# A change to a kernel

A Trainium2 kernel in raw Bass. Each change is traced through the code before it is run; then its result is given, and at the end why.

## The inputs

From the reference program:

~~~python
kernel_name = 'mk_dlrm_tower_d1_rec_r8_8b07ad'
~~~

The reference program's inputs, by name, type and shape:

~~~text
dense_ctx: float32 [2048, 16]
ids: int32 [2048, 39]
tbl_0: float32 [12500, 16]
tbl_1: float32 [1250, 16]
tbl_2: float32 [125000, 16]
tbl_3: float32 [1000, 16]
tbl_4: float32 [125000, 16]
tbl_5: float32 [12500, 16]
tbl_6: float32 [12500, 16]
tbl_7: float32 [1250, 16]
tbl_8: float32 [1250, 16]
tbl_9: float32 [1000, 16]
tbl_10: float32 [1000, 16]
tbl_11: float32 [1000, 16]
tbl_12: float32 [1000, 16]
tbl_13: float32 [1250, 16]
tbl_14: float32 [1250, 16]
tbl_15: float32 [1000, 16]
tbl_16: float32 [125000, 16]
tbl_17: float32 [12500, 16]
tbl_18: float32 [1250, 16]
tbl_19: float32 [1250, 16]
tbl_20: float32 [12500, 16]
tbl_21: float32 [125000, 16]
tbl_22: float32 [125000, 16]
tbl_23: float32 [1000, 16]
tbl_24: float32 [1250, 16]
tbl_25: float32 [1000, 16]
tbl_26: float32 [1000, 16]
tbl_27: float32 [1000, 16]
tbl_28: float32 [1000, 16]
tbl_29: float32 [12500, 16]
tbl_30: float32 [12500, 16]
tbl_31: float32 [1000, 16]
tbl_32: float32 [1000, 16]
tbl_33: float32 [12500, 16]
tbl_34: float32 [125000, 16]
tbl_35: float32 [125000, 16]
tbl_36: float32 [1250, 16]
tbl_37: float32 [1000, 16]
tbl_38: float32 [125000, 16]
W_top1: float32 [272, 512]
b_top1: float32 [512]
W_top2: float32 [512, 256]
b_top2: float32 [256]
W_top3: float32 [256, 1]
L0_rec_w0: float32 [39, 39, 128]
L0_rec_w1: float32 [39, 64, 128]
L0_rec_w2: float32 [39, 64, 128]
L0_rec_b0: float32 [128]
L0_rec_b1: float32 [128]
L0_rec_b2: float32 [128]
~~~

## The kernel

This version passes the check below. Parts that the changes do not touch are left out, as marked.

~~~python
import concourse.bass as bass
from concourse import mybir
from contextlib import ExitStack
F32 = mybir.dt.float32
I32 = mybir.dt.int32
F32R = mybir.dt.float32r
ALU = mybir.AluOpType
ACT = mybir.ActivationFunctionType
AXIS = mybir.AxisListType
B, F, D, P = 2048, 39, 16, 128
S = 128
HALF = S // 2
GROUPS = B // P
CHUNKS = 4
CB = P // CHUNKS
N = CB * D
DIAG = 3
T0 = 7
R0 = DIAG * F
R0_LAST = 2 * F
TX = 20
WRAP = 20
COLS = B * D
QUAD = 4
RING = 4
SL0, SLX = -(-T0 // QUAD), TX // QUAD
SLC = SL0 + 2 * SLX
L0_FIRST = range(0, T0, QUAD)
FIRST_TILE = (0, 4, 16, 8, 12)
SPLITS = {0: [(0, 0, 2)],
          1: [(0, 0, 2), (1, 0, 2), (2, 0, 2), (2, 3, 1), (3, 0, 2), (4, 0, 2)],
          2: [(0, 0, 2), (1, 0, 2), (2, 0, 2), (2, 3, 1), (3, 0, 2), (4, 0, 2)]}
EARLY = {1: 4, 2: 4}
SPLITS_C = sum(len(SPLITS[n]) for n in SPLITS)
GATHERS_AHEAD = 30
GATHERS_AT = [range(30, F), range(0, 10), range(10, 20), range(20, 30)]
PAIR_RING = 2
PAIRS = {n: sum(m == 2 for _, _, m in SPLITS[n]) for n in SPLITS}
assert CHUNKS * sum(PAIRS.values()) % PAIR_RING == 0
SPLIT_TILES = {n: [(FIRST_TILE if n else L0_FIRST)[k] + at + i
                   for k, at, m in SPLITS[n] for i in range(m) if m == 2] for n in SPLITS}
PLAIN_TILES = {n: [t for t in range(TX - 1 if n else T0) if t not in SPLIT_TILES[n]] for n in SPLITS}
W_ORDER = (1, 2, 0)
W_SPLITS = {n: len(SPLIT_TILES[n]) + (n > 0) for n in SPLITS}
X0_DIAG_DMAS, X0_PAIRS_DMAS, ST_DMAS = 2 * DIAG, 3, 4
RAW_DMAS, WEIGHT_DMAS, TOP_DMAS = 2, 3, 10
H1, H2, DENSE = 512, 256, 16
DENSE_ROWS = 2 * 32 + DENSE
BT2, WT3 = 3 + H1 // P, 3 + (H1 + H2) // P
COLUMNS = WT3 + H2 // P
NB = 512
assert CB < NB < B and len(SPLITS[0]) == 1
def top_order():
    steps = []
    for n in range(B // NB + 1):
        if n < B // NB:
            steps += [("h1", n, m) for m in range(H1 // P)]
        if n > 0:
            steps += [("h2", n - 1, m) for m in range(H2 // P)] + [("y", n - 1, 0)]
    return steps
TOP_ORDER = top_order()
TOP_STEPS = len(TOP_ORDER)
def last_h1(n):
    return TOP_ORDER.index(("h1", n, H1 // P - 1)) + 1
def build(nc, tables, ids, dense_t, w0f, w0s, w1, w2, small, wt1, wt1c, wt2, out):
    xt = nc.dram_tensor("x0_transposed", [F + WRAP, COLS], F32, kind="Internal").ap()
    sums = nc.dram_tensor("sums", [2, P, B], F32, kind="Internal").ap()
    ctx = ExitStack()
    with ctx:
        def sb(name, shape, dt=F32):
            return ctx.enter_context(nc.sbuf_tensor(name, shape, dt))
        def ps(name):
            return ctx.enter_context(nc.psum_tensor(name, [P, N], F32))
        def sem(name):
            return ctx.enter_context(nc.semaphore(name))
        x0_pairs = [sb(f"x0_pairs{i}", [P, TX, N]) for i in range(2)]
        x0_diag = sb("x0_diag", [P, T0 + 1, N])
        prod = sb("prod", [P, RING, QUAD, N])
        pair_hi = sb("pair_hi", [P, PAIR_RING, 2, N], F32R)
        pair_lo = sb("pair_lo", [P, PAIR_RING, 2, N], F32R)
        half_parts = sb("half_parts", [P, N], F32R)
# ... lines 82 to 87 left out
        w_plain = [sb(f"w{n}_plain", [P, len(PLAIN_TILES[n]), S]) for n in SPLITS]
        w_hi = [sb(f"w{n}_hi", [P, W_SPLITS[n], S], F32R) for n in SPLITS]
        w_lo = [sb(f"w{n}_lo", [P, W_SPLITS[n], S], F32R) for n in SPLITS]
# ... lines 91 to 93 left out
        def early_part(first, tiles):
            return x0_pairs[1][:, first:first + 4, :].rearrange("p a n -> p (a n)")[:, 0:tiles * S]
        w0_raw, w0_swapped = early_part(0, T0)[0:R0], early_part(4, T0)[0:R0]
        w_raw = [w0_raw[:, 0:W_SPLITS[0] * S], early_part(8, W_SPLITS[1]), early_part(12, W_SPLITS[2])]
        def top_part(first, n):
            return x0_pairs[0][:, first:first + n, :].rearrange("p a n -> p (a n)")
# ... lines 100 to 107 left out
        dense_parts = pair_hi[0:DENSE_ROWS].rearrange("p a b n -> p (a b n)")
# ... lines 109 to 112 left out
        xk1, xk2 = ps("xk1"), ps("xk2")
# ... lines 114 to 125 left out
        gathered = sem("gathered")
# ... lines 127 to 129 left out
        x0_diag_in = sem("x0_diag_in")
        x0_pairs_in = [sem(f"x0_pairs_in{i}") for i in range(2)]
        prod_ready = sem("prod_ready")
        hi_ready = sem("hi_ready")
        lo_ready = [sem("lo0_ready"), sem("lo1_ready"), sem("lo2_ready")]
        slot_free = sem("slot_free")
        xk_ready = [sem("xk1_ready"), sem("xk2_ready")]
        direct01_ready = sem("direct01_ready")
# ... lines 138 to 148 left out
        def low_part(engine, layer, pos, at, n, pair):
            held, rows = prod[:, pos % RING], P if layer else R0
            if n == 1:
                engine.tensor_tensor(half_parts[HALF:P], held[HALF:P, at, :],
                                     half_parts[HALF:P].bitcast(F32),
                                     ALU.subtract).then_inc(lo_ready[layer], 1)
            else:
                engine.tensor_tensor(pair_lo[0:rows, pair % PAIR_RING], held[0:rows, at:at + 2, :],
                                     pair_hi[0:rows, pair % PAIR_RING].bitcast(F32),
                                     ALU.subtract).then_inc(lo_ready[layer], 1)
        def diag_band(engine, chunk, i):
            rows = slice(i * F, (i + 1) * F)
            shifted = bass.AP(tensor=chunk.tensor, offset=chunk[i:i + F].offset,
                              ap=[[COLS, F], [DIAG * COLS, T0], [1, N]])
            engine.dma_start(x0_diag[rows, 0:T0, :], shifted).then_inc(x0_diag_in, 16)
            engine.dma_start(x0_diag[rows, T0, :], chunk[0:F]).then_inc(x0_diag_in, 16)
        def pairs_half(engine, chunk, c, half):
            src = chunk[half:half + F - 1].rearrange("(t two) n -> t two n", two=2)[:, 0, :]
            engine.dma_start(x0_pairs[c % 2][half * HALF:(half + 1) * HALF, 0:TX - 1, :],
                             src.partition_broadcast(HALF)).then_inc(x0_pairs_in[c % 2], 16)
# ... lines 169 to 183 left out
            def ahead(value):
                return value if isinstance(value, int) else sp.snap(value)
            def store_group(bt):
                first = ahead(bt * (P * D))
                sp.wait_ge(stage_ready, 2 * (bt + 1))
                cols = xt[:, bass.ds(first, P * D)].rearrange(
                    "f (c e n) -> f c e n", c=CHUNKS, e=2)
                for half in range(2):
                    src = stage[half:2 * F:2].rearrange("p c d b -> p c (d b)")
                    sp.dma_start(cols[0:F, :, half, :], src).then_inc(xt_stored, 16)
                    sp.dma_start(cols[F:F + WRAP, :, half, :], src[0:WRAP]).then_inc(xt_stored, 16)
# ... lines 195 to 215 left out
            def store_window(which, bt):
                window, stored = ((window01, window01_stored), (window2, window2_stored))[which]
                cols = sums[which, :, bass.ds(ahead(bt * P), P)]
                sp.dma_start(cols, window).then_inc(stored, 16)
# ... lines 220 to 238 left out
            def group(bt, last):
                for c in range(CHUNKS):
                    if c == 0:
                        sp.wait_ge(summed01, bt * CHUNKS + 1)
                        store_window(0, bt)
                    if c == 1:
                        sp.wait_ge(summed2, bt * CHUNKS + 2)
                        store_window(1, bt)
                    if c == 2 and not last:
                        store_group(bt + 1)
                    if c < CHUNKS - 1:
                        load_chunk(bt, c + 1)
                    elif not last:
                        load_chunk(bt + 1, 0)
                    else:
                        load_top()
# ... lines 255 to 262 left out
        def _(pool):
            nc.gpsimd.memset(ident[:], 0.0).then_inc(ident_zero, 1)
            pool.wait_ge(ident_zero, 1)
            nc.gpsimd.affine_select(out=ident[:], in_=ident[:], compare_op=ALU.not_equal, fill=1.0,
                                    base=0, pattern=[[-1, P]], channel_multiplier=1
                                    ).then_inc(ident_ready, 1)
            def load_indices(bt):
                pool.dma_start(idx[:], ids[bass.ds(bt * P, P), :]).then_inc(idx_in, 16)
            def start_group(bt, first):
                pool.wait_ge(idx_in, 16 * (bt + 1))
                if not first:
                    pool.wait_ge(turned_ready, 2 * bt)
                    pool.sem_inc(waits_held, 1)
            def gather(fields):
                for f in fields:
                    nc.gpsimd.indirect_dma_start(
                        out=emb[:, f * D:(f + 1) * D], out_offset=None, in_=tables[f],
                        in_offset=bass.IndirectOffsetOnAxis(ap=idx[:, f:f + 1], axis=0),
                    ).then_inc(gathered, 16)
            def group(bt, fields_at):
                pair = PAIRS[0]
                fields_done = 0 if isinstance(bt, int) and bt == GROUPS - 1 else GATHERS_AHEAD
                for c in range(CHUNKS):
                    chunk = bt * CHUNKS + c
                    pool.wait_ge(gathered, 16 * ((bt + 1) * F + fields_done))
                    fields = fields_at[c]
                    if fields and fields[0] == 0:
                        pool.sem_inc(waits_held, 1)
                        load_indices(bt + 2)
                    pair, pos = pair + PAIRS[1], SL0 + c * SLC + SLX
                    split = len(SPLITS[0]) + chunk * SPLITS_C + len(SPLITS[1])
                    if not (isinstance(bt, int) and bt == GROUPS - 1 and c == CHUNKS - 1):
                        pair, pos, split = pair + PAIRS[0], pos + SL0, split + len(SPLITS[0])
                    for i, (k, at, n) in enumerate(SPLITS[2]):
                        pool.wait_ge(hi_ready, split + i + 1)
                        if i > 0:
                            pool.wait_ge(lo_ready[2], chunk * len(SPLITS[2]) + i)
                        low_part(nc.gpsimd, 2, pos + k, at, n, pair)
                        pair += n == 2
                    if fields and fields[0] == 0:
                        start_group(bt + 2, False)
                    gather(fields)
                    fields_done += len(fields)
            load_indices(0)
            start_group(0, True)
            gather(range(F))
            pool.wait_ge(gathered, 16 * F)
            load_indices(1)
            start_group(1, False)
            gather(range(0, GATHERS_AHEAD))
            with pool.Fori(0, GROUPS - 2) as bt:
                group(bt, GATHERS_AT)
            group(GROUPS - 2, GATHERS_AT[:1] + [[]] * (CHUNKS - 1))
            group(GROUPS - 1, [[]] * CHUNKS)
        @block.vector
        def _(dve):
# ... lines 319 to 333 left out
            def product(slot, pos, a, xk):
                rows, n = a.shape[0], a.shape[1]
                dve.wait_ge(slot_free, slot + 1)
                nc.vector.tensor_tensor(prod[0:rows, pos % RING, 0:n, :], a,
                                        xk.unsqueeze(1).broadcast_to([rows, n, N]),
                                        ALU.mult).then_inc(prod_ready, 1)
            def products(steps, split, pair, next_chunk):
                late = []
                for n, k, copies, xk, slot, pos in steps:
                    if n == k == 0:
                        dve.wait_ge(x0_diag_in, 16 * X0_DIAG_DMAS * (next_chunk + 1))
                    first, rows, tiles = (FIRST_TILE[k], P, TX) if n else (L0_FIRST[k], R0, T0)
                    product(slot, pos, copies[0:rows, first:min(first + QUAD, tiles), :], xk[0:rows])
                    if (n, k) != (1, 1):
                        for item in late:
                            split, pair = subtract(item, split, pair)
                        late = []
                    late += [(n, pos, at, m) for at_slot, at, m in SPLITS[n] if at_slot == k]
                for item in late:
                    split, pair = subtract(item, split, pair)
            def subtract(item, split, pair):
                n, pos, at, m = item
                dve.wait_ge(hi_ready, split + 1)
                low_part(nc.vector, n, pos, at, m, pair)
                return split + 1, pair + (m == 2)
            def sum01(bt, c):
                dve.wait_ge(direct01_ready, 2 * (bt * CHUNKS + c) + 2)
                if c == 0:
                    dve.wait_ge(window01_stored, 16 * (bt + 1))
                nc.vector.tensor_reduce(window01[:, c * CB:(c + 1) * CB],
                                        direct01[:].rearrange("p (d b) -> p b d", b=CB),
                                        AXIS.X, ALU.add).then_inc(summed01, 1)
            def sum2(bt, c):
                dve.wait_ge(direct2_ready, bt * CHUNKS + c + 1)
                if c == 1:
                    dve.wait_ge(window2_stored, 16 * (bt + 1))
                at = (c + CHUNKS - 1) % CHUNKS * CB
                nc.vector.tensor_reduce(window2[:, at:at + CB],
                                        z[2][:].rearrange("p (d b) -> p b d", b=CB),
                                        AXIS.X, ALU.add).then_inc(summed2, 1)
            def layer(n, copies, xk, slot, pos):
                return [(n, k, copies, xk, slot + k, pos + k) for k in range(SLX if n else SL0)]
            products(layer(0, x0_diag, x0_diag[:, T0, :], 0, 0), 0, 0, 0)
            nc.vector.memset(z[2][:], 0.0).then_inc(summed2, 1)
            def group(bt, last):
                pair = PAIRS[0]
                for c in range(CHUNKS):
                    chunk = bt * CHUNKS + c
                    slot, pos = SL0 + chunk * SLC, SL0 + c * SLC
                    split = len(SPLITS[0]) + chunk * SPLITS_C
                    copies = x0_pairs[c % 2]
                    dve.wait_ge(x0_pairs_in[c % 2],
                                16 * X0_PAIRS_DMAS * (bt * (CHUNKS // 2) + c // 2 + 1))
                    dve.wait_ge(xk_ready[0], chunk + 1)
                    steps = layer(1, copies, xk1, slot, pos)
                    pair_after = pair + PAIRS[1]
                    if not (last and c == CHUNKS - 1):
                        steps += layer(0, x0_diag, x0_diag[:, T0, :], slot + SLX, pos + SLX)
                        pair_after += PAIRS[0]
                    products(steps, split, pair, chunk + 1)
                    slot, pos = slot + len(steps), pos + len(steps)
                    sum2(bt, c)
                    dve.wait_ge(xk_ready[1], chunk + 1)
                    for k in range(SLX):
                        product(slot + k, pos + k, copies[:, FIRST_TILE[k]:FIRST_TILE[k] + QUAD, :],
                                xk2[:])
                        if k == 1:
                            sum01(bt, c)
                    pair = pair_after + PAIRS[2]
# ... lines 403 to 418 left out
        def _(act):
            def fill_stage(bt):
                if not (isinstance(bt, int) and bt == 0):
                    act.wait_ge(xt_stored, 16 * ST_DMAS * bt)
                for q in range(2):
                    act.wait_ge(turned_ready, 2 * bt + q + 1)
                    nc.scalar.copy(stage[0:2 * F, :, 4 * q:4 * q + 4, :].rearrange("p c d b -> p d c b"),
                                   turned[q][0:2 * F].rearrange("p (d c b) -> p d c b", d=4, c=CHUNKS)
                                   ).then_inc(stage_ready, 1)
            def round_splits(splits, rows, slot, pos, pair, held_by):
                for k, at, n in splits:
                    act.wait_ge(prod_ready, slot + k + 1)
                    held = prod[0:rows, (pos + k) % RING]
                    if n == 1:
                        nc.scalar.copy(half_parts[:], held[:, at, :]).then_inc(hi_ready, 1)
                    else:
                        act.wait_ge(slot_free, RING + held_by[-PAIR_RING] + 1)
                        nc.scalar.copy(pair_hi[0:rows, pair % PAIR_RING], held[:, at:at + 2, :]
                                       ).then_inc(hi_ready, 1)
                        held_by.append(slot + k)
                        pair += 1
                return pair
            def hand_on(layer, xk, b, slots):
                act.wait_ge(slot_free, RING + slots)
                nc.scalar.activation(xk[0:HALF], z[layer][0:HALF], ACT.Relu, bias=b[0:HALF])
                nc.scalar.activation(xk[HALF:P], z[layer][0:HALF], ACT.Relu, bias=b[0:HALF]
                                     ).then_inc(xk_ready[layer], 1)
            def chunk_columns(bt, c):
                first = bt * (P * D) + c * N
                return xt[:, bass.ds(first if isinstance(bt, int) else act.snap(first), N)]
            def load_last_band(bt, c):
                if c == 0:
                    act.wait_ge(xt_stored, 16 * ST_DMAS * (bt + 1))
                act.wait_ge(summed2, bt * CHUNKS + c)
                diag_band(nc.scalar, chunk_columns(bt, c), DIAG - 1)
            def load_second_half(bt, c):
                if c == 0:
                    act.wait_ge(xt_stored, 16 * ST_DMAS * (bt + 1))
                pairs_half(nc.scalar, chunk_columns(bt, c), c, 1)
            def direct_0():
                nc.scalar.activation(direct01[HALF:P], z[0][HALF:P], ACT.Relu, bias=b0_sb[HALF:P]
                                     ).then_inc(direct01_ready, 1)
            def direct_2(chunk, slots):
                act.wait_ge(slot_free, RING + slots)
                act.wait_ge(summed2, chunk + 1)
                nc.scalar.activation(z[2][:], z[2][:], ACT.Relu, bias=b2_sb
                                     ).then_inc(direct2_ready, 1)
# ... lines 466 to 479 left out
            (k, at, n), = SPLITS[0]
            act.wait_ge(prod_ready, k + 1)
            nc.scalar.copy(pair_hi[0:R0, 0], prod[0:R0, k, at:at + n, :]).then_inc(hi_ready, 1)
            hand_on(0, xk1, b0_sb, SL0)
            direct_0()
            load_last_band(0, 1)
            def group(bt, last):
                pair = PAIRS[0]
                before = SL0 + bt * CHUNKS * SLC
                held_by = [before - SLX + k for k, _, n in SPLITS[2] if n == 2]
                for c in range(CHUNKS):
                    chunk = bt * CHUNKS + c
                    slot, pos = SL0 + chunk * SLC, SL0 + c * SLC
                    pair = round_splits(SPLITS[1][:1], P, slot, pos, pair, held_by)
                    if c < CHUNKS - 1:
                        load_second_half(bt, c + 1)
                    elif not last:
                        load_second_half(bt + 1, 0)
                    pair = round_splits(SPLITS[1][1:EARLY[1]], P, slot, pos, pair, held_by)
                    direct_2(chunk, slot)
                    pair = round_splits(SPLITS[1][EARLY[1]:], P, slot, pos, pair, held_by)
                    slot, pos = slot + SLX, pos + SLX
                    if not (last and c == CHUNKS - 1):
                        pair = round_splits(SPLITS[0], R0, slot, pos, pair, held_by)
                    hand_on(1, xk2, b1_sb, slot)
                    nc.scalar.activation(direct01[0:HALF], z[1][HALF:P], ACT.Relu, bias=b1_sb[HALF:P]
                                         ).then_inc(direct01_ready, 1)
                    if c == 1 and not last:
                        fill_stage(bt + 1)
                    if last and c == CHUNKS - 1:
                        round_splits(SPLITS[2], P, slot, pos, pair, held_by)
                    else:
                        slot, pos = slot + SL0, pos + SL0
                        pair = round_splits(SPLITS[2][:EARLY[2]], P, slot, pos, pair, held_by)
                        hand_on(0, xk1, b0_sb, slot)
                        act.wait_ge(summed01, chunk + 2)
                        direct_0()
                        pair = round_splits(SPLITS[2][EARLY[2]:], P, slot, pos, pair, held_by)
                        if c + 2 < CHUNKS:
                            load_last_band(bt, c + 2)
                        elif not last:
                            load_last_band(bt + 1, c + 2 - CHUNKS)
# ... lines 522 to 544 left out
        def _(pe):
            def transpose_group(bt):
                pe.wait_ge(gathered, 16 * F * (bt + 1))
                if not (isinstance(bt, int) and bt == 0):
                    pe.wait_ge(stage_ready, 2 * bt)
                for d in range(D // 2):
                    ins = nc.tensor.transpose(turned[d // 4][0:2 * F, d % 4 * P:(d % 4 + 1) * P],
                                              emb[:, d:F * D:D // 2], ident[:])
                    if d % 4 == 3:
                        ins.then_inc(turned_ready, 1)
            def layer(n, slot, pos, split, pair):
                whole, hi, lo, splits = w_plain[n], w_hi[n], w_lo[n], SPLITS[n]
                first_tile = FIRST_TILE if n else L0_FIRST
                last_slot = len(first_tile) - 1
                for k, t in enumerate(first_tile):
                    held = prod[:, (pos + k) % RING]
                    here = [s for s in splits if s[0] == k]
                    places = range(QUAD if n else min(QUAD, T0 - t))
                    plain = [i for i in places if not any(at <= i < at + m for _, at, m in here)]
                    pe.wait_ge(prod_ready, slot + k + 1)
                    for i in plain:
                        rows = P if n else R0_LAST if t + i == T0 - 1 else R0
                        w = whole[0:rows, PLAIN_TILES[n].index(t + i), :]
                        ins = nc.tensor.matmul(z[n][:], w, held[0:rows, i, :],
                                               start=(k == 0 and i == plain[0]),
                                               stop=(k == last_slot and not here and i == plain[-1]))
                    for s in here:
                        _, at, m = s
                        pe.wait_ge(lo_ready[n], split + 1)
                        if m == 1:
                            terms = [(lo[:, W_SPLITS[n] - 1, :], half_parts[:]),
                                     (hi[:, W_SPLITS[n] - 1, :], half_parts[:])]
                        else:
                            terms = []
                            for i in range(2):
                                j = SPLIT_TILES[n].index(t + at + i)
                                rows = P if n else R0
                                p_hi = pair_hi[0:rows, pair % PAIR_RING, i, :]
                                p_lo = pair_lo[0:rows, pair % PAIR_RING, i, :]
                                w_h, w_l = hi[0:rows, j, :], lo[0:rows, j, :]
                                terms += [(w_l, p_hi), (w_h, p_lo), (w_h, p_hi)]
                            pair += 1
                        for i, (w, x) in enumerate(terms):
                            ins = nc.tensor.matmul(z[n][:], w, x, start=False,
                                                   stop=(k == last_slot and s is here[-1]
                                                         and i == len(terms) - 1))
                        split = split + 1
                    ins.then_inc(slot_free, 1)
                return pair
            pe.wait_ge(ident_ready, 1)
            transpose_group(0)
            pe.wait_ge(w0_summed, 2)
            pe.wait_ge(w_split, 3)
            pe.wait_ge(weights_in, 16 * WEIGHT_DMAS)
            layer(0, 0, 0, 0, 0)
            def group(bt, last):
                pair = PAIRS[0]
                for c in range(CHUNKS):
                    chunk = bt * CHUNKS + c
                    slot, pos = SL0 + chunk * SLC, SL0 + c * SLC
                    pe.wait_ge(direct01_ready, 2 * chunk + 1)
                    pair = layer(1, slot, pos, chunk * len(SPLITS[1]), pair)
                    slot, pos = slot + SLX, pos + SLX
                    if c == 1 and not last:
                        transpose_group(bt + 1)
                    if not (last and c == CHUNKS - 1):
                        pair = layer(0, slot, pos, (chunk + 1) * len(SPLITS[0]), pair)
                        slot, pos = slot + SL0, pos + SL0
                    pe.wait_ge(summed2, chunk + 2)
                    pair = layer(2, slot, pos, chunk * len(SPLITS[2]), pair)
            with pe.Fori(0, GROUPS - 1) as bt:
# ... lines 616 to 645 left out
def kernel(**inputs):
# ... lines 647 to 655 left out
        t, rows = j // DIAG, slice(j % DIAG * F, (j % DIAG + 1) * F)
# ... lines 657 to 659 left out
    def by_tile(w, n):
        rows = w.reshape(F * HALF, S)
        tiles = [rows[t * P:(t + 1) * P] for t in PLAIN_TILES[n] + SPLIT_TILES[n]]
        tiles.append(np.concatenate([rows[(TX - 1) * P:]] * 2))
        return np.ascontiguousarray(np.stack(tiles, axis=1))
    def thrice(rows):
        out = np.zeros((DENSE_ROWS, rows.shape[1]), rows.dtype)
        for first in (0, 32, 64):
            out[first:first + DENSE] = rows
        return out
# ... lines 670 to 684 left out
    aps = {k: nc.dram_tensor(k, a.shape, mybir.dt.from_np(a.dtype), kind="ExternalInput").ap()
           for k, a in arrays.items()}
    out = nc.dram_tensor("out_y", (1, B), F32, kind="ExternalOutput").ap()
# ... lines 688 to 692 left out
~~~

## The check

Each version is built for the chip and then run in the instruction-level simulator with its race detector on. The run must end, and the outputs must be finite and agree with the reference within bounds. A version can fail by a data race, a semaphore race, a deadlock, NaN or inf, wrong values, a read of memory that it has not written, or a refusal by the build. The simulator fills memory that was never written with NaN and refuses most reads of bytes that still belong to an earlier tile. The race detector takes semaphore waits and drains, with what follows from them, as order. Queue order serves between TensorE's matmuls and transposes, except in the row-tile case below; on another engine it does not order a compute instruction's write after an earlier compute instruction's read, whatever the distance. It also counts as data races, when nothing orders them, two engines on one PSUM bank and 32-partition quadrant, reads included; two matmuls from different row tiles of one tiling mode into one bank and quadrant; and two Pool instructions in which different Q7 cores both read or both write the same 16 partitions, the cores being counted from each operand's start partition. A wait on an engine's compute instruction covers its earlier compute instructions. Most reads of SBUF or PSUM bytes last written under another tensor's name are refused, padding included.

## Change 1, to the kernel above

~~~diff
--- before.py
+++ after.py
@@ -27,18 +27,33 @@
 SLC = SL0 + 2 * SLX
 L0_FIRST = range(0, T0, QUAD)
 FIRST_TILE = (0, 4, 16, 8, 12)
-SPLITS = {0: [(0, 0, 2)],
-          1: [(0, 0, 2), (1, 0, 2), (2, 0, 2), (2, 3, 1), (3, 0, 2), (4, 0, 2)],
-          2: [(0, 0, 2), (1, 0, 2), (2, 0, 2), (2, 3, 1), (3, 0, 2), (4, 0, 2)]}
-EARLY = {1: 4, 2: 4}
+V, G = "VectorE", "GpSimd"
+SPLITS = {0: [(0, 0, 4, V)],
+          1: [(0, 0, 2, V), (1, 0, 2, G), (1, 2, 2, V), (2, 0, 2, V), (2, 3, 1, G), (3, 0, 2, G),
+              (4, 0, 2, G)],
+          2: [(0, 0, 2, G), (1, 0, 2, G), (2, 0, 2, G), (2, 3, 1, V), (3, 0, 2, G), (3, 2, 2, V),
+              (4, 0, 2, G)]}
+EARLY = {1: 5, 2: 4}
 SPLITS_C = sum(len(SPLITS[n]) for n in SPLITS)
-GATHERS_AHEAD = 30
-GATHERS_AT = [range(30, F), range(0, 10), range(10, 20), range(20, 30)]
-PAIR_RING = 2
-PAIRS = {n: sum(m == 2 for _, _, m in SPLITS[n]) for n in SPLITS}
-assert CHUNKS * sum(PAIRS.values()) % PAIR_RING == 0
+def lows(n, engine):
+    return sum(who == engine for _, _, _, who in SPLITS[n])
+LOWS_C = {who: sum(lows(n, who) for n in SPLITS) for who in (V, G)}
+assert lows(0, G) == 0
+GATHERS_AHEAD = 31
+GATHERS_AT = [(range(31, F), (1, 1, 1, 5, 0)), (range(0, 10), (1, 1, 1, 5, 2)),
+              (range(10, 20), (1, 1, 1, 5, 2)), (range(20, 31), (1, 1, 1, 5, 3))]
+NO_GATHERS = (range(0), (0, 0, 0, 0, 0))
+assert all(len(fields) == sum(at) for fields, at in GATHERS_AT)
+PARTS = 6
+PLACES, tile = {}, 0
+for n in (1, 0, 2):
+    PLACES[n] = []
+    for _, _, m, _ in SPLITS[n]:
+        PLACES[n].append(tile % PARTS)
+        tile += m if m > 1 else 0
+assert all(place + m <= PARTS for n in SPLITS for (_, _, m, _), place in zip(SPLITS[n], PLACES[n]))
 SPLIT_TILES = {n: [(FIRST_TILE if n else L0_FIRST)[k] + at + i
-                   for k, at, m in SPLITS[n] for i in range(m) if m == 2] for n in SPLITS}
+                   for k, at, m, _ in SPLITS[n] for i in range(m) if m > 1] for n in SPLITS}
 PLAIN_TILES = {n: [t for t in range(TX - 1 if n else T0) if t not in SPLIT_TILES[n]] for n in SPLITS}
 W_ORDER = (1, 2, 0)
 W_SPLITS = {n: len(SPLIT_TILES[n]) + (n > 0) for n in SPLITS}
@@ -76,8 +91,8 @@
         x0_pairs = [sb(f"x0_pairs{i}", [P, TX, N]) for i in range(2)]
         x0_diag = sb("x0_diag", [P, T0 + 1, N])
         prod = sb("prod", [P, RING, QUAD, N])
-        pair_hi = sb("pair_hi", [P, PAIR_RING, 2, N], F32R)
-        pair_lo = sb("pair_lo", [P, PAIR_RING, 2, N], F32R)
+        hi_parts = sb("hi_parts", [P, PARTS, N], F32R)
+        lo_parts = sb("lo_parts", [P, PARTS, N], F32R)
         half_parts = sb("half_parts", [P, N], F32R)
         logit01 = sb("logit01", [P, NB])
         logit2 = sb("logit2", [P, NB])
@@ -105,7 +120,7 @@
         early01, early2 = top_part(17, 3), top_part(13, 3)
         window01, window2 = logit01[:, NB - P:], logit2[:, NB - P:]
         h1_sb = x0_diag[:].rearrange("p (i m) n -> p i m n", i=2)
-        dense_parts = pair_hi[0:DENSE_ROWS].rearrange("p a b n -> p (a b n)")
+        dense_parts = hi_parts[0:DENSE_ROWS, 0:B // N].rearrange("p t n -> p (t n)")
         wt1c_parts = half_parts[0:DENSE_ROWS]
         z = [ps("z0"), ps("z1"), ps("z2")]
         turned = [ps("turned0"), ps("turned1")]
@@ -131,7 +146,7 @@
         x0_pairs_in = [sem(f"x0_pairs_in{i}") for i in range(2)]
         prod_ready = sem("prod_ready")
         hi_ready = sem("hi_ready")
-        lo_ready = [sem("lo0_ready"), sem("lo1_ready"), sem("lo2_ready")]
+        lo_ready = {V: sem("lo_vector_ready"), G: sem("lo_gpsimd_ready")}
         slot_free = sem("slot_free")
         xk_ready = [sem("xk1_ready"), sem("xk2_ready")]
         direct01_ready = sem("direct01_ready")
@@ -146,16 +161,16 @@
         top_hi_ready = sem("top_hi_ready")
         top_lo_ready = sem("top_lo_ready")
         y_stored = sem("y_stored")
-        def low_part(engine, layer, pos, at, n, pair):
+        def low_part(engine, layer, pos, at, m, place, done):
             held, rows = prod[:, pos % RING], P if layer else R0
-            if n == 1:
+            if m == 1:
                 engine.tensor_tensor(half_parts[HALF:P], held[HALF:P, at, :],
                                      half_parts[HALF:P].bitcast(F32),
-                                     ALU.subtract).then_inc(lo_ready[layer], 1)
+                                     ALU.subtract).then_inc(done, 1)
             else:
-                engine.tensor_tensor(pair_lo[0:rows, pair % PAIR_RING], held[0:rows, at:at + 2, :],
-                                     pair_hi[0:rows, pair % PAIR_RING].bitcast(F32),
-                                     ALU.subtract).then_inc(lo_ready[layer], 1)
+                engine.tensor_tensor(lo_parts[0:rows, place:place + m, :], held[0:rows, at:at + m, :],
+                                     hi_parts[0:rows, place:place + m, :].bitcast(F32),
+                                     ALU.subtract).then_inc(done, 1)
         def diag_band(engine, chunk, i):
             rows = slice(i * F, (i + 1) * F)
             shifted = bass.AP(tensor=chunk.tensor, offset=chunk[i:i + F].offset,
@@ -279,30 +294,34 @@
                         out=emb[:, f * D:(f + 1) * D], out_offset=None, in_=tables[f],
                         in_offset=bass.IndirectOffsetOnAxis(ap=idx[:, f:f + 1], axis=0),
                     ).then_inc(gathered, 16)
+            def lows_of(n, chunk, done, split, pos, gathers):
+                for i, (k, at, m, who) in enumerate(SPLITS[n]):
+                    if who == G:
+                        pool.wait_ge(hi_ready, split + i + 1)
+                        if done > 0:
+                            pool.wait_ge(lo_ready[G], chunk * LOWS_C[G] + done)
+                        low_part(nc.gpsimd, n, pos + k, at, m, PLACES[n][i], lo_ready[G])
+                        done += 1
+                        gather(next(gathers, []))
+                return done
             def group(bt, fields_at):
-                pair = PAIRS[0]
-                fields_done = 0 if isinstance(bt, int) and bt == GROUPS - 1 else GATHERS_AHEAD
                 for c in range(CHUNKS):
                     chunk = bt * CHUNKS + c
-                    pool.wait_ge(gathered, 16 * ((bt + 1) * F + fields_done))
-                    fields = fields_at[c]
-                    if fields and fields[0] == 0:
+                    fields, counts = fields_at[c]
+                    ends = [sum(counts[:i + 1]) for i in range(len(counts))]
+                    gathers = iter([fields[end - count:end] for end, count in zip(ends, counts)])
+                    if c == 1 and len(fields):
+                        pool.wait_ge(gathered, 16 * (bt + 2) * F)
                         pool.sem_inc(waits_held, 1)
                         load_indices(bt + 2)
-                    pair, pos = pair + PAIRS[1], SL0 + c * SLC + SLX
-                    split = len(SPLITS[0]) + chunk * SPLITS_C + len(SPLITS[1])
+                        start_group(bt + 2, False)
+                    split, pos = len(SPLITS[0]) + chunk * SPLITS_C, SL0 + c * SLC
+                    done = lows_of(1, chunk, 0, split, pos, gathers)
+                    split, pos = split + len(SPLITS[1]), pos + SLX
                     if not (isinstance(bt, int) and bt == GROUPS - 1 and c == CHUNKS - 1):
-                        pair, pos, split = pair + PAIRS[0], pos + SL0, split + len(SPLITS[0])
-                    for i, (k, at, n) in enumerate(SPLITS[2]):
-                        pool.wait_ge(hi_ready, split + i + 1)
-                        if i > 0:
-                            pool.wait_ge(lo_ready[2], chunk * len(SPLITS[2]) + i)
-                        low_part(nc.gpsimd, 2, pos + k, at, n, pair)
-                        pair += n == 2
-                    if fields and fields[0] == 0:
-                        start_group(bt + 2, False)
-                    gather(fields)
-                    fields_done += len(fields)
+                        split, pos = split + len(SPLITS[0]), pos + SL0
+                    lows_of(2, chunk, done, split, pos, iter([]))
+                    gather(next(gathers))
             load_indices(0)
             start_group(0, True)
             gather(range(F))
@@ -312,8 +331,8 @@
             gather(range(0, GATHERS_AHEAD))
             with pool.Fori(0, GROUPS - 2) as bt:
                 group(bt, GATHERS_AT)
-            group(GROUPS - 2, GATHERS_AT[:1] + [[]] * (CHUNKS - 1))
-            group(GROUPS - 1, [[]] * CHUNKS)
+            group(GROUPS - 2, GATHERS_AT[:1] + [NO_GATHERS] * (CHUNKS - 1))
+            group(GROUPS - 1, [NO_GATHERS] * CHUNKS)
         @block.vector
         def _(dve):
             dve.sem_inc(slot_free, RING)
@@ -337,25 +356,23 @@
                 nc.vector.tensor_tensor(prod[0:rows, pos % RING, 0:n, :], a,
                                         xk.unsqueeze(1).broadcast_to([rows, n, N]),
                                         ALU.mult).then_inc(prod_ready, 1)
-            def products(steps, split, pair, next_chunk):
-                late = []
-                for n, k, copies, xk, slot, pos in steps:
-                    if n == k == 0:
-                        dve.wait_ge(x0_diag_in, 16 * X0_DIAG_DMAS * (next_chunk + 1))
-                    first, rows, tiles = (FIRST_TILE[k], P, TX) if n else (L0_FIRST[k], R0, T0)
-                    product(slot, pos, copies[0:rows, first:min(first + QUAD, tiles), :], xk[0:rows])
-                    if (n, k) != (1, 1):
-                        for item in late:
-                            split, pair = subtract(item, split, pair)
-                        late = []
-                    late += [(n, pos, at, m) for at_slot, at, m in SPLITS[n] if at_slot == k]
-                for item in late:
-                    split, pair = subtract(item, split, pair)
-            def subtract(item, split, pair):
-                n, pos, at, m = item
-                dve.wait_ge(hi_ready, split + 1)
-                low_part(nc.vector, n, pos, at, m, pair)
-                return split + 1, pair + (m == 2)
+            def subtract(late, split):
+                for n, pos, place, k, at, m, who in late:
+                    if who == V:
+                        dve.wait_ge(hi_ready, split + 1)
+                        low_part(nc.vector, n, pos + k, at, m, place, lo_ready[V])
+                    split += 1
+                return split
+            def splits_of(n, pos, slot):
+                return [(n, pos, place, *s) for s, place in zip(SPLITS[n], PLACES[n]) if s[0] == slot]
+            def products(n, copies, xk, slot, pos, late, split):
+                first_tile, rows, tiles = (FIRST_TILE, P, TX) if n else (L0_FIRST, R0, T0)
+                for k, first in enumerate(first_tile):
+                    product(slot + k, pos + k, copies[0:rows, first:min(first + QUAD, tiles), :],
+                            xk[0:rows])
+                    split = subtract(late, split)
+                    late = splits_of(n, pos, k)
+                return late, split
             def sum01(bt, c):
                 dve.wait_ge(direct01_ready, 2 * (bt * CHUNKS + c) + 2)
                 if c == 0:
@@ -371,12 +388,11 @@
                 nc.vector.tensor_reduce(window2[:, at:at + CB],
                                         z[2][:].rearrange("p (d b) -> p b d", b=CB),
                                         AXIS.X, ALU.add).then_inc(summed2, 1)
-            def layer(n, copies, xk, slot, pos):
-                return [(n, k, copies, xk, slot + k, pos + k) for k in range(SLX if n else SL0)]
-            products(layer(0, x0_diag, x0_diag[:, T0, :], 0, 0), 0, 0, 0)
+            dve.wait_ge(x0_diag_in, 16 * X0_DIAG_DMAS)
+            late, split = products(0, x0_diag, x0_diag[:, T0, :], 0, 0, [], 0)
+            subtract(late, split)
             nc.vector.memset(z[2][:], 0.0).then_inc(summed2, 1)
             def group(bt, last):
-                pair = PAIRS[0]
                 for c in range(CHUNKS):
                     chunk = bt * CHUNKS + c
                     slot, pos = SL0 + chunk * SLC, SL0 + c * SLC
@@ -385,21 +401,25 @@
                     dve.wait_ge(x0_pairs_in[c % 2],
                                 16 * X0_PAIRS_DMAS * (bt * (CHUNKS // 2) + c // 2 + 1))
                     dve.wait_ge(xk_ready[0], chunk + 1)
-                    steps = layer(1, copies, xk1, slot, pos)
-                    pair_after = pair + PAIRS[1]
+                    late, split = products(1, copies, xk1, slot, pos, [], split)
+                    slot, pos = slot + SLX, pos + SLX
                     if not (last and c == CHUNKS - 1):
-                        steps += layer(0, x0_diag, x0_diag[:, T0, :], slot + SLX, pos + SLX)
-                        pair_after += PAIRS[0]
-                    products(steps, split, pair, chunk + 1)
-                    slot, pos = slot + len(steps), pos + len(steps)
+                        dve.wait_ge(x0_diag_in, 16 * X0_DIAG_DMAS * (chunk + 2))
+                        late, split = products(0, x0_diag, x0_diag[:, T0, :], slot, pos,
+                                                     late, split)
+                        slot, pos = slot + SL0, pos + SL0
+                    split = subtract(late, split)
                     sum2(bt, c)
                     dve.wait_ge(xk_ready[1], chunk + 1)
+                    late = []
                     for k in range(SLX):
                         product(slot + k, pos + k, copies[:, FIRST_TILE[k]:FIRST_TILE[k] + QUAD, :],
                                 xk2[:])
                         if k == 1:
                             sum01(bt, c)
-                    pair = pair_after + PAIRS[2]
+                        split = subtract(late, split)
+                        late = splits_of(2, pos, k)
+                    split = subtract(late, split)
             with dve.Fori(0, GROUPS - 1) as bt:
                 group(bt, False)
             group(GROUPS - 1, True)
@@ -425,19 +445,18 @@
                     nc.scalar.copy(stage[0:2 * F, :, 4 * q:4 * q + 4, :].rearrange("p c d b -> p d c b"),
                                    turned[q][0:2 * F].rearrange("p (d c b) -> p d c b", d=4, c=CHUNKS)
                                    ).then_inc(stage_ready, 1)
-            def round_splits(splits, rows, slot, pos, pair, held_by):
-                for k, at, n in splits:
+            def round_splits(n, some, slot, pos, used_by):
+                rows = P if n else R0
+                for (k, at, m, _), place in list(zip(SPLITS[n], PLACES[n]))[some]:
                     act.wait_ge(prod_ready, slot + k + 1)
                     held = prod[0:rows, (pos + k) % RING]
-                    if n == 1:
+                    if m == 1:
                         nc.scalar.copy(half_parts[:], held[:, at, :]).then_inc(hi_ready, 1)
                     else:
-                        act.wait_ge(slot_free, RING + held_by[-PAIR_RING] + 1)
-                        nc.scalar.copy(pair_hi[0:rows, pair % PAIR_RING], held[:, at:at + 2, :]
+                        act.wait_ge(slot_free, RING + used_by[place + m - 1] + 1)
+                        nc.scalar.copy(hi_parts[0:rows, place:place + m, :], held[:, at:at + m, :]
                                        ).then_inc(hi_ready, 1)
-                        held_by.append(slot + k)
-                        pair += 1
-                return pair
+                        used_by.update({place + i: slot + k for i in range(m)})
             def hand_on(layer, xk, b, slots):
                 act.wait_ge(slot_free, RING + slots)
                 nc.scalar.activation(xk[0:HALF], z[layer][0:HALF], ACT.Relu, bias=b[0:HALF])
@@ -477,48 +496,48 @@
             diag_band(nc.scalar, chunk_columns(0, 0), DIAG - 1)
             pairs_half(nc.scalar, chunk_columns(0, 0), 0, 1)
             assert len(SPLITS[0]) == 1
-            (k, at, n), = SPLITS[0]
+            (k, at, m, _), = SPLITS[0]
             act.wait_ge(prod_ready, k + 1)
-            nc.scalar.copy(pair_hi[0:R0, 0], prod[0:R0, k, at:at + n, :]).then_inc(hi_ready, 1)
+            nc.scalar.copy(hi_parts[0:R0, 0:m, :], prod[0:R0, k, at:at + m, :]).then_inc(hi_ready, 1)
             hand_on(0, xk1, b0_sb, SL0)
             direct_0()
             load_last_band(0, 1)
             def group(bt, last):
-                pair = PAIRS[0]
                 before = SL0 + bt * CHUNKS * SLC
-                held_by = [before - SLX + k for k, _, n in SPLITS[2] if n == 2]
+                used_by = {place + i: before - SLX + k for (k, _, m, _), place
+                           in zip(SPLITS[2], PLACES[2]) if m > 1 for i in range(m)}
                 for c in range(CHUNKS):
                     chunk = bt * CHUNKS + c
                     slot, pos = SL0 + chunk * SLC, SL0 + c * SLC
-                    pair = round_splits(SPLITS[1][:1], P, slot, pos, pair, held_by)
+                    act.wait_ge(prod_ready, slot + 1)
                     if c < CHUNKS - 1:
                         load_second_half(bt, c + 1)
                     elif not last:
                         load_second_half(bt + 1, 0)
-                    pair = round_splits(SPLITS[1][1:EARLY[1]], P, slot, pos, pair, held_by)
+                    round_splits(1, slice(0, EARLY[1]), slot, pos, used_by)
                     direct_2(chunk, slot)
-                    pair = round_splits(SPLITS[1][EARLY[1]:], P, slot, pos, pair, held_by)
+                    round_splits(1, slice(EARLY[1], None), slot, pos, used_by)
                     slot, pos = slot + SLX, pos + SLX
                     if not (last and c == CHUNKS - 1):
-                        pair = round_splits(SPLITS[0], R0, slot, pos, pair, held_by)
+                        round_splits(0, slice(0, None), slot, pos, used_by)
                     hand_on(1, xk2, b1_sb, slot)
                     nc.scalar.activation(direct01[0:HALF], z[1][HALF:P], ACT.Relu, bias=b1_sb[HALF:P]
                                          ).then_inc(direct01_ready, 1)
+                    if c + 2 < CHUNKS:
+                        load_last_band(bt, c + 2)
+                    elif not last:
+                        load_last_band(bt + 1, c + 2 - CHUNKS)
                     if c == 1 and not last:
                         fill_stage(bt + 1)
                     if last and c == CHUNKS - 1:
-                        round_splits(SPLITS[2], P, slot, pos, pair, held_by)
+                        round_splits(2, slice(0, None), slot, pos, used_by)
                     else:
                         slot, pos = slot + SL0, pos + SL0
-                        pair = round_splits(SPLITS[2][:EARLY[2]], P, slot, pos, pair, held_by)
+                        round_splits(2, slice(0, EARLY[2]), slot, pos, used_by)
                         hand_on(0, xk1, b0_sb, slot)
                         act.wait_ge(summed01, chunk + 2)
                         direct_0()
-                        pair = round_splits(SPLITS[2][EARLY[2]:], P, slot, pos, pair, held_by)
-                        if c + 2 < CHUNKS:
-                            load_last_band(bt, c + 2)
-                        elif not last:
-                            load_last_band(bt + 1, c + 2 - CHUNKS)
+                        round_splits(2, slice(EARLY[2], None), slot, pos, used_by)
             with act.Fori(0, GROUPS - 1) as bt:
                 group(bt, False)
             group(GROUPS - 1, True)
@@ -552,66 +571,77 @@
                                               emb[:, d:F * D:D // 2], ident[:])
                     if d % 4 == 3:
                         ins.then_inc(turned_ready, 1)
-            def layer(n, slot, pos, split, pair):
-                whole, hi, lo, splits = w_plain[n], w_hi[n], w_lo[n], SPLITS[n]
+            def plain_part(n, t, i, held, first, last):
+                rows = P if n else R0_LAST if t + i == T0 - 1 else R0
+                w = w_plain[n][0:rows, PLAIN_TILES[n].index(t + i), :]
+                return nc.tensor.matmul(z[n][:], w, held[0:rows, i, :], start=first, stop=last)
+            def split_part(n, t, s, place, lows, first, last):
+                _, at, m, who = s
+                hi, lo = w_hi[n], w_lo[n]
+                pe.wait_ge(lo_ready[who], lows[who] + 1)
+                if m == 1:
+                    terms = [(lo[:, W_SPLITS[n] - 1, :], half_parts[:]),
+                             (hi[:, W_SPLITS[n] - 1, :], half_parts[:])]
+                else:
+                    terms = []
+                    for i in range(m):
+                        j = SPLIT_TILES[n].index(t + at + i)
+                        rows = P if n else R0
+                        p_hi, p_lo = hi_parts[0:rows, place + i, :], lo_parts[0:rows, place + i, :]
+                        w_h, w_l = hi[0:rows, j, :], lo[0:rows, j, :]
+                        terms += [(w_l, p_hi), (w_h, p_lo), (w_h, p_hi)]
+                for i, (w, x) in enumerate(terms):
+                    ins = nc.tensor.matmul(z[n][:], w, x, start=(first and i == 0),
+                                           stop=(last and i == len(terms) - 1))
+                return ins
+            def layer(n, slot, pos, lows):
                 first_tile = FIRST_TILE if n else L0_FIRST
                 last_slot = len(first_tile) - 1
                 for k, t in enumerate(first_tile):
                     held = prod[:, (pos + k) % RING]
-                    here = [s for s in splits if s[0] == k]
+                    here = [s for s in zip(SPLITS[n], PLACES[n]) if s[0][0] == k]
                     places = range(QUAD if n else min(QUAD, T0 - t))
-                    plain = [i for i in places if not any(at <= i < at + m for _, at, m in here)]
+                    plain = [i for i in places
+                             if not any(at <= i < at + m for (_, at, m, _), _ in here)]
                     pe.wait_ge(prod_ready, slot + k + 1)
                     for i in plain:
-                        rows = P if n else R0_LAST if t + i == T0 - 1 else R0
-                        w = whole[0:rows, PLAIN_TILES[n].index(t + i), :]
-                        ins = nc.tensor.matmul(z[n][:], w, held[0:rows, i, :],
-                                               start=(k == 0 and i == plain[0]),
-                                               stop=(k == last_slot and not here and i == plain[-1]))
-                    for s in here:
-                        _, at, m = s
-                        pe.wait_ge(lo_ready[n], split + 1)
-                        if m == 1:
-                            terms = [(lo[:, W_SPLITS[n] - 1, :], half_parts[:]),
-                                     (hi[:, W_SPLITS[n] - 1, :], half_parts[:])]
-                        else:
-                            terms = []
-                            for i in range(2):
-                                j = SPLIT_TILES[n].index(t + at + i)
-                                rows = P if n else R0
-                                p_hi = pair_hi[0:rows, pair % PAIR_RING, i, :]
-                                p_lo = pair_lo[0:rows, pair % PAIR_RING, i, :]
-                                w_h, w_l = hi[0:rows, j, :], lo[0:rows, j, :]
-                                terms += [(w_l, p_hi), (w_h, p_lo), (w_h, p_hi)]
-                            pair += 1
-                        for i, (w, x) in enumerate(terms):
-                            ins = nc.tensor.matmul(z[n][:], w, x, start=False,
-                                                   stop=(k == last_slot and s is here[-1]
-                                                         and i == len(terms) - 1))
-                        split = split + 1
+                        ins = plain_part(n, t, i, held, k == 0 and i == plain[0],
+                                         k == last_slot and not here and i == plain[-1])
+                    for i, (s, place) in enumerate(here):
+                        ins = split_part(n, t, s, place, lows, False,
+                                         k == last_slot and i == len(here) - 1)
+                        lows[s[3]] = lows[s[3]] + 1
                     ins.then_inc(slot_free, 1)
-                return pair
+            def layer0(slot, pos, lows):
+                pe.wait_ge(prod_ready, slot + SL0)
+                held = prod[:, (pos + SL0 - 1) % RING]
+                t = L0_FIRST[SL0 - 1]
+                for i in range(T0 - t):
+                    plain_part(0, t, i, held, i == 0, False)
+                s, = SPLITS[0]
+                split_part(0, 0, s, PLACES[0][0], lows, False, True).then_inc(slot_free, SL0)
+                lows[s[3]] = lows[s[3]] + 1
             pe.wait_ge(ident_ready, 1)
             transpose_group(0)
             pe.wait_ge(w0_summed, 2)
             pe.wait_ge(w_split, 3)
             pe.wait_ge(weights_in, 16 * WEIGHT_DMAS)
-            layer(0, 0, 0, 0, 0)
+            layer0(0, 0, {V: 0, G: 0})
             def group(bt, last):
-                pair = PAIRS[0]
                 for c in range(CHUNKS):
                     chunk = bt * CHUNKS + c
                     slot, pos = SL0 + chunk * SLC, SL0 + c * SLC
-                    pe.wait_ge(direct01_ready, 2 * chunk + 1)
-                    pair = layer(1, slot, pos, chunk * len(SPLITS[1]), pair)
-                    slot, pos = slot + SLX, pos + SLX
+                    lows = {V: len(SPLITS[0]) + chunk * LOWS_C[V], G: chunk * LOWS_C[G]}
                     if c == 1 and not last:
                         transpose_group(bt + 1)
+                    pe.wait_ge(direct01_ready, 2 * chunk + 1)
+                    layer(1, slot, pos, lows)
+                    slot, pos = slot + SLX, pos + SLX
                     if not (last and c == CHUNKS - 1):
-                        pair = layer(0, slot, pos, (chunk + 1) * len(SPLITS[0]), pair)
+                        layer0(slot, pos, lows)
                         slot, pos = slot + SL0, pos + SL0
                     pe.wait_ge(summed2, chunk + 2)
-                    pair = layer(2, slot, pos, chunk * len(SPLITS[2]), pair)
+                    layer(2, slot, pos, lows)
             with pe.Fori(0, GROUPS - 1) as bt:
                 group(bt, False)
             group(GROUPS - 1, True)
~~~

### Trace

1. Hunks in order, no judgement.
 - Constants: SPLITS gains engine tags; new LOWS_C, GATHERS_AT counts, PARTS=6, PLACES.
 - SBUF: `hi_parts`/`lo_parts` [P,6,512]; `dense_parts` takes four parts.
 - Semaphores: `lo_ready` becomes one per engine.
 - `low_part` takes m and place.
 - Pool: lows for layers 1 and 2, gathers between them, index load and `start_group` at c==1, per-chunk `gathered` waits gone.
 - DVE: `products`/`subtract` rewritten; lows in layer 2.
 - ACT: `used_by` map; `load_second_half` before the first split; `load_last_band` moved up.
 - PE: `layer0` with one `then_inc(slot_free, SL0)`; transposes moved before layer 1.

2. Constants by hand. T0=7, SL0=2, SLX=5, SLC=12.
 - Layer 1: V at (0,0),(1,2),(2,0); G at (1,0),(2,3),(3,0),(4,0).
 - Layer 2: G five, V two. LOWS_C = {V: 3+1+2=6, G: 9}; SPLITS_C=15.
 - PLACES[1]=0,2,4,0,2(half),2,4; PLACES[0]=0; PLACES[2]=4,0,2,4(half),4,0,2. The place assertion holds.
 - Gather counts: 8, 10, 10 and 11, equal to the range lengths.

3. Tiles. SPLIT_TILES[1] = 0,1,4,5,6,7,16,17,8,9,12,13; plain is 2,3,10,11,14,15,18. Could an empty `plain` break the start flag? Layer 1 k=1 and layer 2 k=3 have none, but start is set only at k=0, where plain is [2,3]. In `layer0`, tile 4 starts, then 5, 6 with 78 rows, then tiles 0..3. Each z has exactly one start, first in issue order. W_SPLITS of 13 fits the 16 tiles of `early_part`.

4. Space per partition. x0_pairs 81920, x0_diag 16384, prod 32768, parts 24576, half 2048, logits 4096. Weight tiles: 17 plain + 2×30 split = 77×512 = 39424. Sum 201216. Shapes implied by use: emb 2496, idx 156, stage 4096, ident 512, giving 208476 plus small biases, against about 208 KiB. If `direct01` were in SBUF it would be 210524 before those biases. Lines 84 to 87 and 91 to 93 are left out, so the total is not exact; nothing printed exceeds the limit.

5. hi places. Does `used_by[place + m - 1]` cover every part? Chunk 0 starts with before=2: places 0,1 and 4,5 map to slot 0, places 2,3 to slot 1. The initial layer 0 used places 0..3 and freed both slots with one +2, so waits of 5 or 6 are both met only after its last matmul. In chunk 0, layer 1 (2,0) reuses place 0 after L1 slot 0 and (3,0) reuses place 2 after slot 1. Layer 0 takes 0..3 and waits for used_by[3] = L1 slot 3, later than place 0's slot 2. Layer 2 place 0 then waits for layer 0. Last chunk: place 0 comes from L1 slot 2. Each reuse is covered.

6. lo places and engines. Could V overwrite what G wrote and PE still reads? Each low waits `hi_ready`; ACT copied after `slot_free`; PE freed after waiting both engines' lows. PE lows at chunk 1 start V=1+6=7, G=9, matching emission order on both engines. DVE's `split` counts G items too, so layer 2 begins at base+8, or base+7 in the last chunk, as does Pool. This is ordered.

7. half_parts has no `slot_free` wait of its own. Its previous reader is slot 2 of the preceding wide layer. Layer 2's first copy waited used_by[5] = L1 slot 4; the next layer 1's first copy waited L2 slot 3. Both are past slot 2.

8. Pool cores. The half low starts at partition 64, so its cores differ from full-row ones. `if done > 0` waits on `chunk * 9 + done`, before and after it in layer 1. The unwaited first low of a chunk follows the full-row (4,0), with the same cores on the same partitions. Layer 2's half is on V. The operands are SBUF.

9. Gathers. Removed: the per-chunk waits. Kept: at c==1, `gathered ≥ 16*(bt+2)*F`. With bt=0: 39 + 31 + 8 = 78 gathers were issued by the end of chunk 0, and the wait is for 78×16. `idx` is then idle. `start_group(2)` waits turned_ready 4, so emb is free, and no group-2 gather can help meet PE's wait for group 1. At bt=14 chunk 0 issues 31..38 and the rest are empty. No mixed increments appear.
 Can Pool stall at c==1? PE transposes group bt+1 before layer 1 of chunk 1, needing chunk 0's lows and the gathers of group bt+1, already issued, and an earlier fill_stage. No cycle.

10. ACT's moved loads. `load_second_half` now follows only `prod_ready ≥ slot+1`; that proves DVE finished the prior chunk's layer 2 reads. For chunk 0 the target also held raw weights. The removed slot_free wait is replaced by the prologue's `hand_on(0, ...)`, which waited slot_free 6, after PE passed w_split and w0_summed.
 `load_last_band(T)` waits summed2 ≥ T = chunk+2, which is sum2(chunk), after DVE's last x0_diag read. DVE needs only direct_2 and the layer 0 split, both earlier on ACT. At c==1 sum2 also needs window2_stored, stored by SP once sum2(c=0) is done. At c==2 the xt_stored wait needs stage data filled at c==1. `load_chunk` is left out; its waits are not seen.

11. Ring progress. DVE L1 k=4 needs L1 slot 0 freed; its V low is issued after product 1. L0 k=1 (slot 6) needs slot 2, whose half copy is within EARLY[1]=5, before direct_2. L2 k=2 (slot 9) needs slot 5, freed with slot 6 by `layer0`; its V low was issued before sum2. L2 k=4 (slot 11) needs slot 7, a G low. ACT's (4,0) in layer 2 needs slot 9 free, whose V half low follows product 3. direct_0's wait for summed01 is met after product 1. No cycle found.

12. The +2 on a matmul. The Trainium skill's overview says compute semaphores increment by 1. Is `then_inc(slot_free, SL0)` refused? The passing code's `sem_inc(slot_free, RING)` is a different instruction, so it does not settle this. No printed line shows the builder rejecting it, and the value is consistent for every waiter. This stays a residual risk.

13. Top phase. dense_parts is 4×512 = 2048 columns = B, as before. `load_top` and the later release waits are left out.

14. Weighing. No fault follows from the printed lines. The riskiest new access is ACT's four-part layer 0 write over places 0..3, closed by `used_by[place + m - 1]`. The remaining doubts are the +2 increment, tight space and unseen code. The forecast is a pass.

Verdict before the run: it passes the check (chance of passing: 77 in 100).

### Result

The version failed with a data race.

~~~text
RaceCondition: Serialization hazard (Pool instruction with Q7 core 4 reading SBUF partitions 64-79 then Pool instruction with Q7 core 0 reading SBUF partitions 64-79): the earlier instruction completes at semaphore $111 >= 1136 and engine Pool has only waited for $111 >= 624 when the current instruction issues; two Q7 cores both reading, or both writing, the same 16 SBUF partitions at the same time can corrupt data and hang the Pool engine (seen on trn2 hardware). Make the Pool engine wait for the earlier instruction's completion before it issues the current one.
Earlier instruction:
I-518 :  PL DMACopy out=[dt.float32@emb_set+496:[[624, 128], [1, 16]]] in=[dt.float32@in_tbl_31_set:[[16, 1000], [1, 16]], dt.int32@idx_set+31:[[39, 128], [1, 1]], R[Pool_last_index_516]] queue=qPoolDynamic mode=Copy oob_is_err=True cce_op=AluOpType.bypass single_packet=False ant_dge_precooked=False  update:S[gathered]+=16
Current instruction:
I-527 :  PL TensorTensor wait:S[lo_gpsimd_ready]>=R[Pool_tmp_524] out=[dt.float32r@half_parts_set+32768:[[512, 64], [1, 512]]] in=[dt.float32@prod_set+525824:[[8192, 64], [1, 512]], dt.float32@half_parts_set+32768:[[512, 64], [1, 512]]] op=AluOpType.subtract  update:S[lo_gpsimd_ready]++1
~~~

## Trying a fix

Both instructions are Pool's. I-518, the gather of field 31, reads `idx`, core 4 taking partitions 64-79. I-527 is layer 1's half low; its operands start at partition 64, so core 0 takes 64-79. 39 + 31 gathers were issued before field 31, which is the 71st: 71 × 16 = 1136. Pool had waited only for 39 × 16 = 624. The change tags `(2, 3, 1, G)`, gathers after `(1, 0, 2, G)`, and drops the per-chunk `gathered` wait. `counts` also puts a gather straight after the half low, before its `lo_ready[G]` wait. A repair must keep both neighbours from overlapping it. Two waits could, but would hold Pool amid its gathers; VectorE already does layer 2's half low, so it takes this one. The gather counts then need four entries.

~~~diff
--- before.py
+++ after.py
@@ -30,5 +30,5 @@
 V, G = "VectorE", "GpSimd"
 SPLITS = {0: [(0, 0, 4, V)],
-          1: [(0, 0, 2, V), (1, 0, 2, G), (1, 2, 2, V), (2, 0, 2, V), (2, 3, 1, G), (3, 0, 2, G),
+          1: [(0, 0, 2, V), (1, 0, 2, G), (1, 2, 2, V), (2, 0, 2, V), (2, 3, 1, V), (3, 0, 2, G),
               (4, 0, 2, G)],
           2: [(0, 0, 2, G), (1, 0, 2, G), (2, 0, 2, G), (2, 3, 1, V), (3, 0, 2, G), (3, 2, 2, V),
@@ -41,7 +41,7 @@
 assert lows(0, G) == 0
 GATHERS_AHEAD = 31
-GATHERS_AT = [(range(31, F), (1, 1, 1, 5, 0)), (range(0, 10), (1, 1, 1, 5, 2)),
-              (range(10, 20), (1, 1, 1, 5, 2)), (range(20, 31), (1, 1, 1, 5, 3))]
-NO_GATHERS = (range(0), (0, 0, 0, 0, 0))
+GATHERS_AT = [(range(31, F), (2, 1, 5, 0)), (range(0, 10), (2, 1, 5, 2)),
+              (range(10, 20), (2, 1, 5, 2)), (range(20, 31), (2, 1, 5, 3))]
+NO_GATHERS = (range(0), (0, 0, 0, 0))
 assert all(len(fields) == sum(at) for fields, at in GATHERS_AT)
 PARTS = 6
~~~

Every Pool low now covers all rows from partition 0, so its cores match the gathers' on each partition. `LOWS_C` becomes V 7 and G 8, and PE, Pool and VectorE derive their counts from the tags. The gather sums stay 8, 10, 10 and 11. VectorE now waits for the half copy before layer 1's last product; that copy is within `EARLY[1]` and needs only slot 2. A later fault hidden by this one, perhaps in left-out lines, is the main risk. Chance of passing: 80 in 100.

The patched version passed the check.

The run confirms that no fault is left for this check; the patched version was not run on a chip. The patch cures the fault and gives up layer 1's half low on GpSimd and a gather slot after it. Two statements were too strong. "must keep both neighbours from overlapping it": cores counted alike may overlap. "needs only slot 2": ACT first copies `(2, 0, 2, V)`, which waits for layer 1's slot 0 to be freed.

## Why change 1 failed

The rule comes from the check's description: two Pool instructions in which different Q7 cores both read, or both write, the same 16 partitions need order between them, the cores being counted from each operand's start partition. Before the change, `pool.wait_ge(gathered, 16 * ((bt + 1) * F + fields_done))` stood before each chunk's lows, and the gathers followed them all. A chip would be exposed too: the hazard is real on trn2.

The trace in hindsight. Step 8 went wrong. It noted that "The half low starts at partition 64, so its cores differ from full-row ones", but compared it only with other lows and let `if done > 0` close the matter. Gathers never increment `lo_ready[G]`. Step 9 recorded the per-chunk waits as gone and tested `idx`, `emb` and mixed increments, not the core overlap that those waits had also prevented.

The message names only the gather before the half low; the one after it had no wait between either, and the patched version removes both pairs.

Step 12's doubt about the +2 was unfounded for this check: the patched version keeps `then_inc(slot_free, SL0)`. The 78 gathers of step 9 and the 208476 bytes of step 4 hold on recount.

To carry over. When Pool instructions, gathers included, have operands that start at different partitions, compare the Q7 cores of each pair that no wait orders, neighbours or not. Where different cores both read or both write the same 16 partitions, Pool needs a wait or an explicit drain between the two that covers the earlier one; a wait on a later instruction that covers it also serves. Where the cores are the same, this rule asks for no wait. For each removed wait, list the core overlaps it also prevented.
